# A change to a kernel

A Trainium2 kernel in raw Bass. Each change is traced through the code before it is run; then its result is given, and at the end why.

## The inputs

From the reference program:

~~~python
kernel_name = 'mk_conv_preact_d4_conv_nhwc128_r2_ac10bd'
~~~

The reference program's inputs, by name, type and shape:

~~~text
x: float32 [1, 192, 192, 64]
L0_conv_norm_w: float32 [64]
L0_conv_norm_b: float32 [64]
L0_conv_left_w: float32 [64, 64]
L0_conv_left_b: float32 [64]
L0_conv_right_w: float32 [64, 64]
L0_conv_right_b: float32 [64]
L0_conv_lgate_w: float32 [64, 64]
L0_conv_lgate_b: float32 [64]
L0_conv_rgate_w: float32 [64, 64]
L0_conv_rgate_b: float32 [64]
L0_conv_ogate_w: float32 [64, 64]
L0_conv_ogate_b: float32 [64]
L0_conv_ton_w: float32 [64]
L0_conv_ton_b: float32 [64]
L0_conv_out_w: float32 [64, 64]
L0_conv_out_b: float32 [64]
L1_conv_ln1_g: float32 [64]
L1_conv_ln1_b: float32 [64]
L1_conv_W_proj: float32 [64, 256]
L1_conv_W_gate: float32 [64, 64]
L1_conv_ln2_g: float32 [64]
L1_conv_ln2_b: float32 [64]
L1_conv_W_ab: float32 [64, 64]
L2_conv_ln_w: float32 [64]
L2_conv_ln_b: float32 [64]
L2_conv_w1: float32 [512, 64]
L2_conv_w2: float32 [64, 256]
L3_conv_mask: float32 [1, 192, 192]
L3_conv_norm_g: float32 [64]
L3_conv_norm_b: float32 [64]
L3_conv_norm_out_g: float32 [64]
L3_conv_norm_out_b: float32 [64]
L3_conv_Wa: float32 [64, 64]
L3_conv_ba: float32 [64]
L3_conv_Wb: float32 [64, 64]
L3_conv_bb: float32 [64]
L3_conv_Wga: float32 [64, 64]
L3_conv_bga: float32 [64]
L3_conv_Wgb: float32 [64, 64]
L3_conv_bgb: float32 [64]
L3_conv_Wo: float32 [64, 64]
L3_conv_bo: float32 [64]
L3_conv_Wgo: float32 [64, 64]
L3_conv_bgo: float32 [64]
~~~

## The kernel

This version passes the check below. Parts that the changes do not touch are left out, as marked.

~~~python
from contextlib import ExitStack
import numpy as np
import concourse.bass as bass
from concourse import mybir
F32 = mybir.dt.float32
BF16 = mybir.dt.bfloat16
ALU = mybir.AluOpType
ACT = mybir.ActivationFunctionType
AX = mybir.AxisListType
P = 128
N = 192
C = 64
U = 8
ROW = U * C
TILES = N * N // (P * U)
TILES_A = N // U
COLS = TILES * U
GROUPS = C // 2
QUARTERS = 4
GPQ = GROUPS // QUARTERS
GN_COUNT = float(N * N * 2)
# ... lines 22 to 28 left out
PROJ = 5 * C
BLK = 8
BLOCKS = C // BLK
B_SLOTS = 4
CHANNEL_PAIRS = BLK // 2
HID = 256
FP8_MAX = 448.0
SPLIT = float(2 ** 20)
SUBNORMAL = 1.5 * 2.0 ** 14
TRIANGLES = {0: 0, 1: 1, 3: 2}
# ... lines 39 to 48 stand in the diff
    first, start, end = t0 - max(leads), t0 + 2 - min(leads), t0 + n - min(leads)
    turns = 0
    def step(i, buffer, which):
        for lead, f, *ring in stages:
            if which(lead):
                t, m = i(lead), buffer + lead
                f(t, m % 2, m % RING) if ring else f(t, m % 2)
    def peeled(i):
        step(lambda lead: i + lead, i, lambda lead: t0 <= i + lead < t0 + n)
    for i in range(first, start):
        peeled(i)
    if turns:
        with eng.Fori(start, start + turn * (turns - 1) + 1, turn) as i:
            for j in range(turn):
                step(lambda lead: i + (j + lead), start + j, lambda lead: True)
    for i in range(start + turn * turns, end):
        peeled(i)
def wait_free(eng, semaphore, value):
    if not (isinstance(value, int) and value <= 0):
        eng.wait_ge(semaphore, value)
def build(nc, x_in, weights, biases, norms, mask, mlp_norm, w1, w2, out, layers=4):
    with ExitStack() as ctx:
# ... lines 71 to 78 left out
        work = sb("work", [P, 11264])
        def part(buf, lo, n, bufs=2):
            return buf[:, lo:lo + n * bufs].rearrange("p (b f) -> p b f", b=bufs)
        xin, _, _, xn, xnT = (part(work, 1024 * k, ROW) for k in range(5))
        normed = part(work, 1024, ROW, RING)
        sig = part(work, 6144, U * 3 * C)
        fold_ein = part(work, 6144, PROJ + C)
        w_out = work[:, 10368:10368 + 2 * C]
        b_rows = work[:, 0:B_SLOTS * BLK * N].rearrange("p (b s k n) -> p b s k n", b=B_SLOTS, s=2, k=BLK // 2)
# ... lines 88 to 96 stand in the diff
        h_magic = part(wide, 5120, ROW // 2).bitcast(BF16)
        q_in = part(wide, 6144, ROW // 2).bitcast(BF16)
        hidden = part(wide, 0, U * HID, RING)
        scaled = part(wide, 8192, U * HID)
# ... lines 101 to 104 left out
        q_hidT = part(work, 2048, U * HID // 2).bitcast(BF16).rearrange("p b (k n) -> p b k n", n=P)
        x_chan = part(work, 1024, ROW, RING)
        sigma, sigma_row = (part(work, 3072 + 2 * P * k, P) for k in range(2))
        w_centre, w_centre_scale = (work[:, 3584 + P * k:3584 + P * (k + 1)] for k in range(2))
# ... lines 109 to 117 stand in the diff
        ones = sb("ones", [P, P])
        half_power = sb("half_power", [P, U])
# ... lines 120 to 129 left out
        VAR, RSTD, SHIFT = range(3)
# ... lines 131 to 139 left out
        anchor = sb("anchor", [P, C])
        gn_mean = sb("gn_mean", [P, C])
        gn_rstd = sb("gn_rstd", [P, C])
        gn_s = sb("gn_s", [P, 8, GROUPS])
# ... lines 144 to 146 left out
        ps = ctx.enter_context(nc.psum_tensor("ps", [P, 8, 512], F32))
        T_BANK, SUM, SQ = 4, 6, 7
        PAIR_BANKS = (0, 2, 6)
# ... lines 150 to 197 left out
        x_loaded, gate_stored, xnew_stored, mres_loaded, qT_ready, hqT_ready = [
            (one, sem(f"sem_odd_{k}")) for k, one in enumerate((x_loaded, gate_stored, xnew_stored, mres_loaded, qT_ready, hqT_ready))]
        b_staged = [sem(f"sem_b_rows_{k}") for k in range(B_SLOTS)]
        res_loaded = [res_loaded] + [sem(f"sem_res_{k}") for k in range(1, RING)]
        x_whole = [sem(f"sem_whole_{k}") for k in range(len(WHOLE))]
        tri_before = {l: sum(k in TRIANGLES for k in range(l)) for l in range(5)}
        def x_base(l):
# ... lines 205 to 212 stand in the diff
            return (n - b) * (each // 2) + each
        def tile_landed(dmas, l, t, b, ring=2):
            each = 16 * dmas[l]
            return (t - b) * (each // ring) + (each + all_landed(dmas, l, ring))
# ... lines 217 to 228 left out
        def load_b_rows(eng, k, odd):
            for h in range(2):
                for side in range(2):
                    eng.dma_start(b_rows[64 * odd:64 * odd + 64, k % B_SLOTS, side, :, 96 * h:96 * h + 96],
                                  pairs[64 * h:64 * h + 64, side, k * BLK + odd:(k + 1) * BLK:2, N:COLS])\
                        .then_inc(b_staged[k % B_SLOTS], 16)
        block = ctx.enter_context(nc.Block())
        @block.sync
        def _(sp):
            def load_natural(dst, t, free0, signal):
                sp.dma_start(tokens(dst)[0:64], free0[0]).then_inc(signal, 16)
                sp.dma_start(tokens(dst)[64:P], free0[1]).then_inc(signal, 16)
# ... lines 241 to 250 left out
            def rows_of(buffer, pieces):
                size = P // len(pieces)
                return [(tokens(buffer[size * h:size * h + size]), piece) for h, piece in enumerate(pieces)]
# ... lines 254 to 259 left out
            def x_target(l, t, part_b):
                if l == LAST:
                    return [tokens(out[t])]
                if l == 0:
                    return lane_first_rows(t, part_b)
                return [tokens(x_mid[l - 1][t])]
# ... lines 266 to 271 left out
            def load_whole(k):
                lo, hi = WHOLE[k]
# ... lines 274 to 277 left out
            sp.dma_start(wbias[:], biases.partition_broadcast(P)).then_inc(s_params, 16)
            sp.dma_start(mlp_wb[:], mlp_norm.partition_broadcast(P)).then_inc(s_params, 16)
            sp.dma_start(mask_sb[:], mask).then_inc(s_params, 16)
            for k in range(1, len(WHOLE)):
                load_whole(k)
            def load_x(l, t, b, part_b):
                if l in TRIANGLES:
                    wait_free(sp, x_centred, input_base(l) + t - 1)
                else:
                    wait_free(sp, x_turned, t - 1)
                for dst, src in rows_of(xin[:, b, :], x_source(l, t, part_b)):
                    sp.dma_start(dst, src).then_inc(x_loaded[b], 16)
            def load_residual(l, q, t, r, part_b):
                wait_free(sp, xnew_ready, x_base(l) + t - 3)
                for dst, src in rows_of(xres[:, r, :], x_source(l, t, part_b)):
                    sp.dma_start(dst, src).then_inc(res_loaded[r], 16)
                sp.dma_start(gate[:, r, :], gate_dram[TILES * q + t]).then_inc(res_loaded[r], 16)
            def load_residual_mlp(l, t, b):
                wait_free(sp, xnew_ready, x_base(l) + t - 1)
                for dst, src in rows_of(xres_m[:, b, :], x_source(l, t, False)):
                    sp.dma_start(dst, src).then_inc(mres_loaded[b], 16)
            def transpose_q(t, b):
                sp.wait_ge(hq_ready, t + 1)
                sp.dma_start_transpose(q_all[:, t, :, :], q_in[:, b, :]).then_inc(qT_ready[b], 16)
            def transpose_hidden(t, b):
                sp.wait_ge(hid_q, 2 * (t + 1))
                wait_free(sp, mlp_out_ready, t - 1)
# ... lines 305 to 311 stand in the diff
                    for b in range(2):
                        sp.wait_ge(xnew_stored[b], all_landed(X_STORES, l))
                if l in TRIANGLES:
                    q = TRIANGLES[l]
                    def input_stages(part_b, t0):
                        return [(0, lambda t, b: load_x(l, t + t0, b, part_b))]
# ... lines 318 to 331 stand in the diff
                        return [(3, lambda t, b, r: load_residual(l, q, t + t0, r, part_b), RING),
                                (0, lambda t, b: store_x(l, t + t0, b, part_b))]
# ... lines 334 to 340 left out
            for b in range(2):
                sp.wait_ge(xnew_stored[b], all_landed(X_STORES, layers))
                sp.wait_ge(gate_stored[b], 8 * TILES * tri_before[layers])
        @block.gpsimd
        def _(pool):
            pool.memset(ident[:], 0.0).then_inc(s_const, 1)
            pool.memset(ones[:], 1.0).then_inc(s_const, 1)
# ... lines 348 to 353 left out
            def shift(src, r, b):
                wait_free(pool, sums_ready, r - 1)
                pool.tensor_tensor(tokens(shifted[:, b, :]), tokens(src), over_tokens(anchor[:]), ALU.subtract)\
                    .then_inc(shift_ready, 1)
            def group_rstd(l):
                pool.wait_ge(gn_var, l + 1)
                pool.tensor_tensor(gn_s[:, 6, 0:GPQ], gn_s[:, 7, 0:GPQ], half_power[:, 0:GPQ], ALU.pow).then_inc(gn_pow, 1)
            def centre(l, t, b, r):
                if isinstance(t, int) and t < FIRST:
                    return
                pool.wait_ge(x_loaded[b], tile_landed(X_LOADS, l, t, b))
# ... lines 365 to 370 left out
            def scale(l, t, b, r):
# ... lines 372 to 376 left out
            def token_rstd(l, side, t, b):
                n = tr_base(l, side) + t
                pool.wait_ge(var_ready, n + 1)
                wait_free(pool, xn_ready, n - 1)
                wait_free(pool, xn_act, n - 1)
                pool.tensor_tensor(ln_s[:, b, RSTD, :], ln_s[:, b, VAR, :], half_power[:, 0:U], ALU.pow)\
                    .then_inc(rstd_ready, 1)
            def update_mlp(l, t, b):
                pool.wait_ge(prod_ready, x_base(l) + t + 1)
                wait_free(pool, xnew_stored[b], tile_landed(X_STORES, l, t - 2, b))
# ... lines 387 to 396 stand in the diff
                pool.tensor_tensor(tokens(w_bias), over_tokens(mlp_wb[:, 1, :]), over_channels(ident[:, 0:U]), ALU.mult)                    .then_inc(h_weights, 1)
                pool.memset(w_centre, 0.0).then_inc(h_weights, 1)
# ... lines 399 to 403 left out
                pool.tensor_tensor(w_centre_scale.rearrange("p (e c) -> p e c", e=2), w_centre.rearrange("p (e c) -> p e c", e=2),
                                   mlp_wb[:, 0, :].unsqueeze(1).to_broadcast([P, 2, C]), ALU.mult).then_inc(h_weights, 1)
# ... lines 406 to 410 left out
            def hidden_full_scale(t, b, r):
                pool.wait_ge(hid_step, 3 * t + 2)
                pool.tensor_tensor(sg_all[:, t, :], amax_scale[:, r, :], sx2_all[:, t, :], ALU.mult).then_inc(sg_ready, 1)
            for l in range(layers):
# ... lines 415 to 417 left out
                if l in TRIANGLES:
                    q = TRIANGLES[l]
# ... lines 420 to 430 stand in the diff
                                    (-6, lambda t, b: update_mlp(l, t, b)),
                                    (-6, lambda t, b: shift_new(l, t, b))])
        @block.vector
        def _(dve):
# ... lines 435 to 441 stand in the diff
                                        apply_absolute_value=True), 1)
                chain(dve.tensor_reduce(wscale[:, 0, 4:5], wq_raw[:, 512:768], AX.X, ALU.max,
                                        apply_absolute_value=True), 2)
                chain(dve.tensor_scalar(wscale[:, 1, :], wscale[:, 0, :], 1e-12, 1.0 / FP8_MAX, ALU.max, ALU.mult), 3)
                chain(dve.reciprocal(wscale[:, 2, :], wscale[:, 1, :]), 4)
# ... lines 447 to 456 stand in the diff
                    dve.tensor_scalar(wq_y[:, j * P:(j + 1) * P], wq_q[:, j * P:(j + 1) * P], wscale[:, 1, j:j + 1], None, ALU.mult)
                dve.tensor_copy(wq_y[:, 2 * P:4 * P], wq_q[:, 2 * P:4 * P])
                chain(dve.tensor_scalar(wq_y[:, 512:768], wq_q[:, 512:768], wscale[:, 1, 4:5], None, ALU.mult), 9)
            def split_weights():
                dve.wait_ge(s_quant_pe, 1)
# ... lines 462 to 470 left out
            def scale_weights(q, tmp):
                dve.tensor_scalar(tmp[:, 0:PROJ], wfold[:, q, 0:PROJ], nrm_d[:, q, 0:1], None, ALU.mult)
                dve.tensor_scalar(tmp[:, PROJ:], wfold[:, q, PROJ:], nrm_d[:, q, 1:2], None, ALU.mult).then_inc(s_fold, 1)
                dve.tensor_scalar(wfold[:, q, 0:PROJ], wfold[:, q, 0:PROJ], nrm[:, q, 0:1], ROOT_C, ALU.mult, ALU.mult)
                dve.tensor_scalar(wfold[:, q, PROJ:], wfold[:, q, PROJ:], nrm[:, q, 2:3], ROOT_C, ALU.mult, ALU.mult).then_inc(s_fold, 1)
            def fold_biases(q, bank, tmp, steps):
                dve.wait_ge(s_fold_pe, q + 1)
                dve.tensor_tensor(tmp, ps[:, bank, 0:PROJ + C], wbias[:, q, :], ALU.add).then_inc(s_fold, 1)
                dve.wait_ge(s_fold, steps)
                dve.scalar_tensor_tensor(out=wfold[:, q, :], in0=tmp, scalar=ROOT_C / C, in1=wfold[:, q, :],
                                         op0=ALU.mult, op1=ALU.add).then_inc(s_fold, 1)
            def moments_of_input(k):
                lo, hi = WHOLE[k]
                dve.wait_ge(x_whole[k], 16)
                flat = x_all[:, lo:hi, :].rearrange("p t (u g e) -> p (t u) g e", u=U, e=2)
# ... lines 486 to 513 stand in the diff
            dve.tensor_scalar(mlp_wb[:, 0, :], mlp_wb[:, 0, :], ROOT_C, None, ALU.mult)
            dve.tensor_tensor(nrm_d[:], nrm[:, :, 1:4:2], nrm[:, :, 0:3:2], ALU.subtract).then_inc(s_fold, 1)
            dve.wait_ge(s_fold, 1)
# ... lines 517 to 534 stand in the diff
                    step(dve.tensor_tensor(gn_s[:, 3, :], gn_s[:, 2, :], gn_s[:, 2, :], ALU.mult), 3)
                    step(dve.scalar_tensor_tensor(out=gn_s[:, 4, :], in0=gn_s[:, 1, :], scalar=1.0 / GN_COUNT, in1=gn_s[:, 3, :],
                                                  op0=ALU.mult, op1=ALU.subtract), 4)
                    step(dve.tensor_scalar(gn_s[:, 5, :], gn_s[:, 4, :], 0.0, GN_EPS, ALU.max, ALU.add), 5)
                for k in range(QUARTERS):
# ... lines 540 to 547 stand in the diff
                                           mean, ALU.add), 6)
                if l in TRIANGLES:
                    for t in range(FIRST):
# ... lines 551 to 556 left out
                dve.tensor_copy(gn_rstd[:].rearrange("p (g e) -> p g e", e=2),
                                ps[:, 0, 0:GROUPS].unsqueeze(2).to_broadcast([P, GROUPS, 2])).then_inc(gn_ready, 1)
                if l not in TRIANGLES:
# ... lines 560 to 562 left out
                    dve.scalar_tensor_tensor(out=gn_pair[:, 1, :, :], in0=twice(gn_mean[:]), scalar=-1.0, in1=twice(gn_rstd[:]),
                                             op0=ALU.mult, op1=ALU.mult).then_inc(gn_doubled, 1)
                    dve.wait_ge(column_spread, 1)
                    dve.tensor_copy(gn_column[:], ps[:, COLUMN_BANK, 0:2]).then_inc(column_ready, 1)
            def centre(l, t, b, r):
                dve.wait_ge(x_loaded[b], tile_landed(X_LOADS, l, t, b))
# ... lines 569 to 606 left out
            def normalise(l, side, dst, t, b, r):
                n = tr_base(l, side) + t
                src = ln_source(side, t, r)
                dve.wait_ge(shift_step, n + 1)
                if l in TRIANGLES:
                    wait_free(dve, xnT_psum, tr_base(l, side) + t + 1 - dst.shape[1])
                for u in range(DVE_TOKENS[l, side]):
                    last = dve.tensor_scalar(dst[:, r % dst.shape[1], u * C:(u + 1) * C], src(u), small(b, RSTD)[:, u:u + 1],
                                             small(b, SHIFT)[:, u:u + 1], ALU.mult, ALU.add)
                last.then_inc(xn_ready, 1)
# ... lines 617 to 622 left out
            def store_pair(l, pair, t, b):
                q = TRIANGLES[l]
                n = PAIRS * (TILES * q + t) + pair
                bank = PAIR_BANKS[n % 3]
                u0 = 2 * pair
                dst = pairs[:].rearrange("p s c n -> p (s c) n")
# ... lines 629 to 633 left out
                if l == 3:
                    for u in range(2):
                        last = dve.scalar_tensor_tensor(
# ... lines 637 to 639 left out
                else:
                    last = dve.tensor_tensor(dst[:, :, bass.ds(t * U + u0, 2)].rearrange("p k u -> p u k"),
                                             ps[:, bank:bank + 2, 0:VALUES], gates[:, u0:u0 + 2, 0:2 * C], ALU.mult)
                last.then_inc(pair_stored, 1)
            def move_products(q, k):
                for j in range(1, CHANNEL_PAIRS, 2):
                    dve.wait_ge(chan_done, CHANNEL_PAIRS * (BLOCKS * q + k) + j + 1)
                    dve.tensor_copy(pairs[:, 0, k * BLK + 2 * j:k * BLK + 2 * j + 2, :], ps[:, 2 * j:2 * j + 2, 0:COLS]).then_inc(z_dve, 1)
            def gated(l, t, b, r):
                q = TRIANGLES[l]
                dve.wait_ge(out_ready, TILES * q + t + 1)
                dve.wait_ge(res_loaded[r], tile_landed(RES_LOADS, l, t, r, RING))
# ... lines 652 to 661 stand in the diff
                    last = dve.bn_stats(stats[:, b, k, :],
                                        ps[:, CENTRED_BANK + b, 2 * k * C:(2 * k + 2) * C].rearrange("p (e c) -> p c e", e=2))
                last.then_inc(h_moments_ready, 1)
            def h_var(t, b):
                dve.wait_ge(h_moments_ready, t + 1)
                dve.tensor_scalar(var_all[:, t, :], of_stats(b, 2), C * LN_EPS, None, ALU.add).then_inc(h_var_ready, 1)
# ... lines 668 to 671 left out
            def h_clip(t, b):
                dve.wait_ge(h_step, 4 * t + 1)
                dve.scalar_tensor_tensor(out=tok[:, 1, :], in0=sigma[:, b, 0:U], scalar=1e-12, in1=tok[:, 0, :],
                                         op0=ALU.mult, op1=ALU.max).then_inc(h_step, 1)
            def h_scale(t, b):
                dve.wait_ge(h_step, 4 * t + 2)
                dve.tensor_scalar(sx_all[:, t, :], tok[:, 1, :], 1.0 / FP8_MAX, None, ALU.mult).then_inc(h_step, 1)
# ... lines 679 to 702 left out
            def hidden_product(pp, t, b, r):
# ... lines 704 to 706 left out
                bank = 2 * (pp % 2)
# ... lines 708 to 742 left out
            def mlp_update(l, t, b):
                dve.wait_ge(mlp_out_ready, t + 1)
                dve.wait_ge(sg_ready, t + 1)
                wait_free(dve, xnew_ready, x_base(l) + t - 1)
                dve.wait_ge(mres_loaded[b], landed(16, t, b))
                dve.tensor_tensor(tokens(prod_m[:, b, :]), tokens(ps[:, O_BANK, :]),
                                  sg_all[:, bass.ds(t, 1), :].rearrange("p o u -> p (o u)").unsqueeze(2).to_broadcast([P, U, C]),
                                  ALU.mult).then_inc(prod_ready, 1)
            for l in range(layers):
# ... lines 752 to 755 left out
                if l in TRIANGLES:
                    q = TRIANGLES[l]
                    output_weights(q)
                    pipeline(dve, [(3, lambda t, b, r: ln_moments(l, 0, t, b, r), RING),
# ... lines 760 to 763 left out
                                   (2, lambda t, b, r: normalise(l, 0, xn, t, b, r), RING),
                                   (0, lambda t, b: store_pair(l, 2, t, b)),
                                   (0, lambda t, b: store_pair(l, 3, t, b))])
# ... lines 767 to 783 stand in the diff
                                   (0, h_clip), (2, h_var),
                                   (0, h_scale), (-1, h_add), (0, h_inverse), (-1, h_round), (0, h_rescale)])
# ... lines 786 to 788 left out
                    pair = lambda pp: (0, lambda t, b, r: hidden_product(pp, t, b, r), RING)
                    round_ = lambda half: (-3, lambda t, b: hidden_round(half, t, b))
                    add = lambda half: (-3, lambda t, b: hidden_add(half, t, b))
# ... lines 792 to 797 left out
        def _(act):
            def square(r, b):
                act.wait_ge(shift_ready, r + 1)
                wait_free(act, sums_ready, r - 1)
                act.activation(squares[:, b, :], shifted[:, b, :], ACT.Square).then_inc(sq_ready, 1)
# ... lines 803 to 809 left out
            HALF_ONE, HALF_TWO, BOTH = (0,), (1,), (0, 1)
            def normalise(l, side, dst, dst_used, t, b, r, halves=BOTH):
                n = tr_base(l, side) + t
                if 0 in halves:
                    act.wait_ge(shift_step, n + 1)
                    dst_used(t)
                    if side:
                        apart()
                first = DVE_TOKENS[l, side]
                middle = (first + U) // 2
                for u in range(first if 0 in halves else middle, U if 1 in halves else middle):
                    if side == 0:
                        src = normed[:, r, u * C:(u + 1) * C]
                    else:
                        src = pairs[:, 0, :, bass.ds(t * U + u, 1)].rearrange("p c o -> p (c o)")
                    last = act.activation(dst[:, r % dst.shape[1], u * C:(u + 1) * C], src, ACT.Identity,
                                          scale=ln_s[:, b, RSTD, u:u + 1], bias=ln_s[:, b, SHIFT, u:u + 1])
                if 1 in halves:
                    last.then_inc(xn_act, 1)
            def gates(q, pair, t, b):
# ... lines 830 to 835 left out
                bank = PAIR_BANKS[n % 3]
# ... lines 837 to 863 left out
            def relu(pp, t, b):
# ... lines 865 to 867 left out
                bank = 2 * (pp % 2)
                act.activation(relu_a[:, pp % 2, :].rearrange("p (u f) -> p u f", f=HID),
                               ps[:, bank:bank + 2, 0:HID], ACT.Relu).then_inc(relu_ready, 1)
# ... lines 871 to 878 left out
            def hidden_abs(half, t, b):
                part_ = slice(half * HALF * HID, (half + 1) * HALF * HID)
                act.wait_ge(hid_scaled, 2 * t + half + 1)
                act.activation(magic[:, b, part_], scaled[:, b, part_], ACT.Abs, scale=SPLIT).then_inc(hid_abs, 1)
            for l in range(layers):
                if l in TRIANGLES:
                    q = TRIANGLES[l]
                    xn_transposed = lambda side: lambda t: wait_free(act, xnT_psum, tr_base(l, side) + t - (1, 3)[side])
# ... lines 887 to 894 left out
                    act.wait_ge(pair_stored, PAIRS * TILES * (q + 1))
                    for k in range(B_SLOTS):
# ... lines 897 to 913 stand in the diff
                    act.activation(sx2_all[:], sx_all[:], ACT.Square).then_inc(h_squared, 1)
                    pair = lambda pp: (0, lambda t, b: relu(pp, t, b))
                    scale = lambda half: (-2, lambda t, b, r: hidden_scale(half, t, b, r), RING)
                    absolute = lambda half: (-2, lambda t, b: hidden_abs(half, t, b))
# ... lines 918 to 924 stand in the diff
            def add_to_sums(t, r, b, which=(SUM, SQ)):
                pe.wait_ge(sq_ready, r + 1)
                first = isinstance(t, int) and t == 0
                end = isinstance(t, int) and t == TILES - 1
                for bank in which:
                    src = shifted if bank == SUM else squares
                    last = pe.matmul(ps[:, bank, :], ones[:], src[:, b, :], start=first, stop=end, skip_group_check=True)
                if SQ in which:
                    last.then_inc(sums_ready, 1)
            def sum_bias_products(bank, tmp):
# ... lines 935 to 943 stand in the diff
                    pe.transpose(ps[:, 2, j * P:(j + 1) * P], wq_y[:, j * P:(j + 1) * P], ident[:])
                for j in range(2):
                    last = pe.transpose(ps[:, 3, j * C:(j + 1) * C], wq_y[0:C, 512 + j * P:512 + (j + 1) * P], ident[0:C, 0:C])
                last.then_inc(s_quant_pe, 1)
            def transpose_xn(l, side, t, b, r):
                m = tr_base(l, side) + t
                src = xn_out[:, r, :] if side else xn[:, b, :]
                pe.wait_ge(xn_ready, tr_base(l, side) + t + 1)
                pe.wait_ge(xn_act, tr_base(l, side) + t + 1)
                wait_free(pe, xnT_ready, m - 1)
                for k in range(PAIRS):
                    last = pe.transpose(ps[:, T_BANK + b, k * P:(k + 1) * P], src[:, k * P:(k + 1) * P], ident[:])
                last.then_inc(xnT_psum, 1)
# ... lines 957 to 967 left out
            def multiply(q, k):
# ... lines 969 to 974 left out
                def done(c, last):
# ... lines 976 to 1069 left out
            def mlp_out(l, half, t, b):
                if half == 0:
                    pe.wait_ge(hqT_ready[b], 16 * (t // 2 + 1))
                    wait_free(pe, prod_ready, x_base(l) + t)
# ... lines 1074 to 1081 left out
            for l in range(layers):
                pe.wait_ge(gn_picked, l + 1)
                pe.matmul(ps[:, 0, 0:GROUPS], ones[:], gn_roots[:], start=True, stop=True).then_inc(gn_spread, 1)
                if l in TRIANGLES:
# ... lines 1086 to 1088 left out
                    pipeline(pe, [(0, lambda t, b: project(l, 0, t, b)),
                                  (0, lambda t, b: project(l, 1, t, b)),
                                  (1, lambda t, b, r: transpose_xn(l, 0, t, b, r), RING),
                                  (0, lambda t, b: project(l, 2, t, b)),
# ... lines 1093 to 1109 stand in the diff
                    for k in range(2):
                        last = pe.matmul(ps[:, COLUMN_BANK, k:k + 1], gn_pair[:, k, :, :].rearrange("p e c -> p (e c)"), ident[:, 0:1],
                                         start=True, stop=True)
                    last.then_inc(column_spread, 1)
# ... lines 1114 to 1120 stand in the diff
    rest = a.shape[2:]
    part_a = a[:, :P].reshape(TILES_A, U, P, *rest).swapaxes(1, 2)
    part_b = a[:, P:].reshape(2, TILES - TILES_A, U, N - P, *rest)
    part_b = np.moveaxis(part_b, (0, 3), (1, 2)).reshape(TILES - TILES_A, P, U, *rest)
    return np.ascontiguousarray(np.concatenate([part_a, part_b]))
def image_of(tiles):
    part_a = tiles[:TILES_A].swapaxes(1, 2).reshape(N, P, C)
    part_b = tiles[TILES_A:].reshape(TILES - TILES_A, 2, N - P, U, C)
    part_b = np.moveaxis(part_b, (1, 2), (0, 3)).reshape(N, N - P, C)
    return np.ascontiguousarray(np.concatenate([part_a, part_b], axis=1))
def kernel(**inputs):
# ... lines 1132 to 1144 left out
    w1 = a["L2_conv_w1"].reshape(4, P, 1, C)
# ... lines 1146 to 1162 left out
~~~

## The check

Each version is built for the chip and then run in the instruction-level simulator with its race detector on. The run must end, and the outputs must be finite and agree with the reference within bounds. A version can fail by a data race, a semaphore race, a deadlock, NaN or inf, wrong values, a read of memory that it has not written, or a refusal by the build. The simulator fills memory that was never written with NaN and refuses most reads of bytes that still belong to an earlier tile.

## Change 1, to the kernel above

~~~diff
--- before.py
+++ after.py
@@ -39,10 +39,11 @@
 LAST = 3
 FIRST = 2
 RING = 4
-IN_COUNT = 72.0
+PARTS = {0: (9, 9, 9, 9), 1: (9, 9, 9, 6, 3), 2: (9, 9, 9, 6, 3)}
+KEPT = 18
 WHOLE = [(9 * k, 9 * k + 9) for k in range(4)]
 X_LOADS, RES_LOADS, X_STORES = (1, 2, 1, 1), (2, 3, 0, 2), (2, 1, 1, 1)
-DVE_TOKENS = {(0, 0): 3, (0, 1): 2, (1, 0): 3, (1, 1): 2, (2, 0): 1, (3, 0): 2, (3, 1): 2}
+DVE_TOKENS = {(0, 0): 3, (0, 1): 1, (1, 0): 3, (1, 1): 1, (2, 0): 1, (3, 0): 2, (3, 1): 2}
 def pipeline(eng, stages, n=TILES, t0=0):
     leads = [stage[0] for stage in stages]
     turn = RING if any(len(stage) > 2 for stage in stages) else 2
@@ -88,9 +89,9 @@
         xres, gate = part(work, 0, ROW, RING), part(work, 8192, ROW, RING)
         xn_out = part(work, 2048, ROW, RING)
         xnew, shifted, squares = (part(work, 5120 + 1024 * k, ROW) for k in range(3))
-        in_stats = work[:, 6144:6144 + 4 * GROUPS * 6].rearrange("p (k g s) -> p k g s", k=4, g=GROUPS)
-        in_far, in_far2 = (work[:, 7168 + 256 * k:7168 + 256 * (k + 1)].rearrange("p (g j) -> p g j", g=GROUPS) for k in range(2))
-        in_sums = work[:, 7680:7680 + 2 * GROUPS].rearrange("p (k g) -> p k g", k=2)
+        in_stats = work[:, 6144:6144 + 5 * GROUPS * 6].rearrange("p (k g s) -> p k g s", k=5, g=GROUPS)
+        in_far, in_far2 = (work[:, 7168 + 320 * k:7168 + 320 * (k + 1)].rearrange("p (g k e) -> p g k e", g=GROUPS, e=2) for k in range(2))
+        in_sums = work[:, 7808:7808 + 2 * GROUPS].rearrange("p (k g) -> p k g", k=2)
         x_all = pairs[:].rearrange("p a c n -> p (a c n)")[:, 0:TILES * ROW].rearrange("p (t f) -> p t f", t=TILES)
         wide = pairs[:].rearrange("p a c n -> p (a c n)")
         h_scaled, h_added = (part(wide, 1024 * k, ROW) for k in range(2))
@@ -109,9 +110,10 @@
         w_bias = work[:, 3840:3840 + ROW]
         gn_pair = work[:, 4352:4352 + 4 * C].rearrange("p (k e c) -> p k e c", k=2, e=2)
         xres_m, prod_m = part(work, 8192, ROW), part(wide, 17408 + TILES * ROW, ROW)
-        wq_raw, wq_y, wq_magic, wq_added, wq_q = (wide[:, 28672 + 768 * k:28672 + 768 * (k + 1)] for k in range(5))
-        w_rest = wide[:, 28672 + 768 * 5:28672 + 768 * 5 + 640]
-        fold_tmp = part(wide, 24576, PROJ + C)
+        wq_raw, wq_y, wq_magic, wq_added, wq_q = (work[:, 6144 + 768 * k:6144 + 768 * (k + 1)] for k in range(5))
+        w_rest = wide[:, 33152:33152 + 640]
+        fold_tmp = part(wide, 33792, PROJ + C)
+        x_kept = wide[:, 18432:18432 + KEPT * ROW].rearrange("p (t f) -> p t f", t=KEPT)
         rows_all = lambda k: wide[:, 26624 + TILES * U * k:26624 + TILES * U * (k + 1)].rearrange("p (t u) -> p t u", t=TILES)
         ident = sb("ident", [P, P])
         wbias = sb("wbias", [P, 3, PROJ + C])
@@ -205,8 +207,8 @@
             return TILES * l
         def input_base(l):
             return TILES * TRIANGLES[l]
-        def sum_base(l):
-            return TILES * l
+        def new_tile(l, t):
+            return x_kept[:, t % KEPT, :] if l < 2 else xnew[:, t % 2, :]
         def tr_base(l, side):
             return TILES * (2 * TRIANGLES[l] + side)
         def landed(each, n, b):
@@ -305,7 +307,7 @@
                 sp.dma_start_transpose(q_hidT[:, b, :, :], q_hid[:, b, :]).then_inc(hqT_ready[b], 16)
             def store_x(l, t, b, part_b):
                 sp.wait_ge(xnew_ready, x_base(l) + t + 1)
-                for src, dst in rows_of(xnew[:, b, :], x_target(l, t, part_b)):
+                for src, dst in rows_of(new_tile(l, t), x_target(l, t, part_b)):
                     sp.dma_start(dst, src).then_inc(xnew_stored[b], 16)
             for l in range(layers):
                 if l:
@@ -318,14 +320,15 @@
                     by_part(input_stages, l == 1)
                     sp.wait_ge(pair_stored, PAIRS * TILES * (q + 1))
                     for k in range(BLOCKS):
+                        if l == 1 and k == B_SLOTS:
+                            for b in range(2):
+                                sp.wait_ge(gate_stored[b], 8 * TILES * (q + 1))
+                            sp.dma_start(wq_raw[:, 0:512], w1).then_inc(wq_loaded, 16)
+                            sp.dma_start(wq_raw[0:C, 512:768], w2).then_inc(wq_loaded, 16)
                         if k >= B_SLOTS:
                             sp.wait_ge(chan_done, CHANNEL_PAIRS * (BLOCKS * q + k - B_SLOTS + 1))
                         load_b_rows(sp, k, 0)
                     sp.wait_ge(chan_done, CHANNEL_PAIRS * BLOCKS * (q + 1))
-                    if l == 1:
-                        sp.wait_ge(wq_cleared, 1)
-                        sp.dma_start(wq_raw[:, 0:512], w1).then_inc(wq_loaded, 16)
-                        sp.dma_start(wq_raw[0:C, 512:768], w2).then_inc(wq_loaded, 16)
                     for b in range(2):
                         sp.wait_ge(gate_stored[b], 8 * TILES * (q + 1))
                     def output_stages(part_b, t0):
@@ -387,10 +390,9 @@
                 pool.tensor_tensor(xnew[:, b, :], prod_m[:, b, :], xres_m[:, b, :], ALU.add).then_inc(xnew_ready, 1)
             def shift_new(l, t, b):
                 pool.wait_ge(xnew_ready, x_base(l) + t + 1)
-                if l == 0 and t == 0:
-                    pool.wait_ge(s_fold_pe, 3)
+                if t == 0:
                     pool.wait_ge(anchor_ready, 1)
-                shift(xnew[:, b, :], sum_base(l) + t, b)
+                shift(xnew[:, b, :], t, b)
             def mlp_weights():
                 pool.wait_ge(out_ready, 2 * TILES)
                 pool.memset(work[:, 3072:3072 + 2 * P], 0.0).then_inc(h_weights, 1)
@@ -420,11 +422,11 @@
                     pipeline(pool, [(4, lambda t, b, r: scale(l, t, b, r), RING),
                                     (5, lambda t, b, r: centre(l, t, b, r), RING),
                                     (3, lambda t, b: token_rstd(l, 0, t, b))])
-                    tail = [] if l == LAST else [(0, lambda t, b: shift_new(l, t, b))]
                     if l == 1:
-                        pool.wait_ge(chan_done, CHANNEL_PAIRS * BLOCKS * (q + 1))
-                        pool.memset(wq_raw[:, 512:768], 0.0).then_inc(wq_cleared, 1)
-                    pipeline(pool, [(4, lambda t, b: token_rstd(l, 1, t, b))] + tail)
+                        for b in range(2):
+                            pool.wait_ge(gate_stored[b], 8 * TILES * (q + 1))
+                        pool.memset(wq_raw[C:P, 512:768], 0.0).then_inc(wq_cleared, 1)
+                    pipeline(pool, [(4, lambda t, b: token_rstd(l, 1, t, b))])
                 else:
                     pipeline(pool, [(2, h_sigma)])
                     pipeline(pool, [(-2, hidden_full_scale, RING),
@@ -435,7 +437,8 @@
             def chain(ins, n):
                 ins.then_inc(s_quant, 1)
                 dve.wait_ge(s_quant, n)
-            def quantise_weights():
+            def scale_rows():
+                dve.wait_ge(wq_cleared, 1)
                 w1_rows = lambda ap: ap[:, 0:512].rearrange("p (k c) -> p k c", k=4)
                 dve.wait_ge(wq_loaded, 32)
                 chain(dve.tensor_reduce(wscale[:, 0, 0:4], w1_rows(wq_raw)[:, :, 0:C], AX.X, ALU.max,
@@ -447,10 +450,12 @@
                 for j in range(4):
                     dve.tensor_scalar(wq_y[:, j * P:(j + 1) * P], wq_raw[:, j * P:(j + 1) * P], wscale[:, 2, j:j + 1], None, ALU.mult)
                 chain(dve.tensor_scalar(wq_y[:, 512:768], wq_raw[:, 512:768], wscale[:, 2, 4:5], None, ALU.mult), 5)
+            def round_rows():
                 dve.wait_ge(s_quant_abs, 1)
                 chain(dve.tensor_scalar(wq_magic, wq_magic, SUBNORMAL, None, ALU.max), 6)
                 chain(dve.tensor_tensor(wq_added, wq_magic, wq_y, ALU.add), 7)
                 chain(dve.tensor_tensor(wq_q, wq_magic, wq_added, ALU.subtract), 8)
+            def merge_scales():
                 dve.tensor_tensor(wscale[:, 1, 0:2], wscale[:, 1, 0:2], wscale[:, 1, 2:4], ALU.mult).then_inc(s_wscale, 1)
                 dve.wait_ge(s_wscale, 1)
                 for j in range(2):
@@ -486,28 +491,53 @@
                 for g in range(GROUPS):
                     last = dve.bn_stats(in_stats[:, k, g, :], flat[:, :, g, :])
                 last.then_inc(in_moments, 1)
-            def sums_of_input():
-                parts = in_stats[:].rearrange("p k g (e s) -> p g k e s", s=3)
-                each = lambda what: parts[:, :, :, :, what]
-                four = lambda ap: ap.rearrange("p g (k e) -> p g k e", k=4)
-                dve.wait_ge(in_moments, 4)
-                dve.tensor_reduce(in_sums[:, 0, :], each(1), AX.XY, ALU.add).then_inc(in_step, 1)
-                dve.wait_ge(in_summed, 1)
-                dve.tensor_scalar(gn_s[:, 2, :], ps[:, 0, 0:GROUPS], 1.0 / (P * 8), None, ALU.mult).then_inc(in_step, 1)
-                dve.wait_ge(in_step, 2)
-                for k in range(4):
-                    last = dve.tensor_tensor(four(in_far)[:, :, k, :], parts[:, :, k, :, 1],
+            def moments_of_new(l, k, g):
+                lo = sum(PARTS[l + 1][:k])
+                hi = lo + PARTS[l + 1][k]
+                if g == 0:
+                    dve.wait_ge(xnew_ready, x_base(l) + hi)
+                flat = x_kept[:, lo % KEPT:lo % KEPT + hi - lo, :].rearrange("p t (u g e) -> p (t u) g e", u=U, e=2)
+                last = dve.bn_stats(in_stats[:, k, g, :], flat[:, :, g, :])
+                if g == GROUPS - 1:
+                    last.then_inc(in_moments, 1)
+            def beside_update(l, t):
+                if l == 0 and t == 9:
+                    dve.wait_ge(s_fold_pe, 3)
+                if l == 0 and t in (4, 6):
+                    k = t // 2 - 2
+                    fold_biases(k + 1, 2 + k, fold_tmp[:, k, :], 10 + 2 * k)
+                if l < 2:
+                    k, start, step = (0, 9, 4) if t < 18 else (1, 18, 4) if t < 27 else (2, 27, 6) if t < 33 else (3, 33, 11)
+                    for g in range(step * (t - start), min(step * (t - start + 1), GROUPS)):
+                        if g >= 0:
+                            moments_of_new(l, k, g)
+            def sums_of_parts(n):
+                sizes = PARTS[n]
+                parts = in_stats[:, 0:len(sizes), :, :].rearrange("p k g (e s) -> p g k e s", s=3)
+                far, far2 = (ap[:, :, 0:len(sizes), :] for ap in (in_far, in_far2))
+                done = 7 * n
+                dve.wait_ge(in_moments, sum(len(PARTS[k]) for k in range(n + 1)))
+                for k, size in enumerate(sizes):
+                    last = dve.tensor_scalar(far[:, :, k, :], parts[:, :, k, :, 1], float(U * size), None, ALU.mult)
+                last.then_inc(in_step, 1)
+                dve.wait_ge(in_step, done + 1)
+                dve.tensor_reduce(in_sums[:, 0, :], far, AX.XY, ALU.add).then_inc(in_step, 1)
+                dve.wait_ge(in_summed, 2 * n + 1)
+                dve.tensor_scalar(gn_s[:, 2, :], ps[:, 0, 0:GROUPS], 1.0 / GN_COUNT, None, ALU.mult).then_inc(in_step, 1)
+                dve.wait_ge(in_step, done + 3)
+                for k in range(len(sizes)):
+                    last = dve.tensor_tensor(far[:, :, k, :], parts[:, :, k, :, 1],
                                              gn_s[:, 2, :].unsqueeze(2).to_broadcast([P, GROUPS, 2]), ALU.subtract)
                 last.then_inc(in_step, 1)
-                dve.wait_ge(in_step, 3)
-                dve.tensor_tensor(in_far2[:], in_far[:], in_far[:], ALU.mult).then_inc(in_step, 1)
-                dve.wait_ge(in_step, 4)
-                for k in range(4):
-                    last = dve.scalar_tensor_tensor(out=four(in_far)[:, :, k, :], in0=four(in_far2)[:, :, k, :], scalar=IN_COUNT,
+                dve.wait_ge(in_step, done + 4)
+                dve.tensor_tensor(far2, far, far, ALU.mult).then_inc(in_step, 1)
+                dve.wait_ge(in_step, done + 5)
+                for k, size in enumerate(sizes):
+                    last = dve.scalar_tensor_tensor(out=far[:, :, k, :], in0=far2[:, :, k, :], scalar=float(U * size),
                                                     in1=parts[:, :, k, :, 2], op0=ALU.mult, op1=ALU.add)
                 last.then_inc(in_step, 1)
-                dve.wait_ge(in_step, 5)
-                dve.tensor_reduce(in_sums[:, 1, :], in_far[:], AX.X, ALU.add).then_inc(in_step, 1)
+                dve.wait_ge(in_step, done + 6)
+                dve.tensor_reduce(in_sums[:, 1, :], far, AX.XY, ALU.add).then_inc(in_step, 1)
             moments_of_input(0)
             moments_of_input(1)
             dve.wait_ge(s_params, 16 * 5)
@@ -517,18 +547,18 @@
             scale_weights(0, fold_tmp[:, 0, :])
             moments_of_input(2)
             moments_of_input(3)
-            sums_of_input()
+            sums_of_parts(0)
             def group_norm(l):
                 base = 6 * l
                 def step(ins, k):
                     ins.then_inc(gn_step, 1)
                     dve.wait_ge(gn_step, base + k)
-                if l == 0:
-                    dve.wait_ge(in_summed, 2)
+                if l < 3:
+                    dve.wait_ge(in_summed, 2 * (l + 1))
                     dve.tensor_scalar(gn_s[:, 5, :], ps[:, 1, 0:GROUPS], 1.0 / GN_COUNT, GN_EPS, ALU.mult, ALU.add).then_inc(gn_step, 5)
-                    dve.wait_ge(gn_step, 5)
+                    dve.wait_ge(gn_step, base + 5)
                 else:
-                    dve.wait_ge(sums_ready, sum_base(l))
+                    dve.wait_ge(sums_ready, TILES)
                     dve.tensor_reduce(gn_s[:, 0, :], ps[:, SUM, :].rearrange("p (u g e) -> p g u e", u=U, e=2), AX.XY, ALU.add)
                     step(dve.tensor_reduce(gn_s[:, 1, :], ps[:, SQ, :].rearrange("p (u g e) -> p g u e", u=U, e=2), AX.XY, ALU.add), 1)
                     step(dve.tensor_scalar(gn_s[:, 2, :], gn_s[:, 0, :], 1.0 / GN_COUNT, None, ALU.mult), 2)
@@ -540,8 +570,7 @@
                     last = dve.tensor_copy(gn_s[32 * k:32 * k + 32, 7, 0:GPQ], gn_s[32 * k:32 * k + 32, 5, GPQ * k:GPQ * (k + 1)])
                 last.then_inc(gn_var, 1)
                 mean = gn_s[:, 2, :].unsqueeze(2).to_broadcast([P, GROUPS, 2])
-                if l == 0:
-                    dve.tensor_copy(anchor[:].rearrange("p (g e) -> p g e", e=2), mean).then_inc(anchor_ready, 1)
+                if l < 3:
                     step(dve.tensor_copy(gn_mean[:].rearrange("p (g e) -> p g e", e=2), mean), 6)
                 else:
                     step(dve.tensor_tensor(gn_mean[:].rearrange("p (g e) -> p g e", e=2), anchor[:].rearrange("p (g e) -> p g e", e=2),
@@ -652,10 +681,10 @@
                 dve.tensor_tensor(gate[:, r, :], ps[:, b, :], gate[:, r, :], ALU.mult).then_inc(prod_ready, 1)
             def update(l, t, b, r):
                 dve.wait_ge(prod_ready, x_base(l) + t + 1)
-                wait_free(dve, xnew_stored[b], tile_landed(X_STORES, l, t - 2, b))
-                if l != LAST:
-                    wait_free(dve, shift_ready, sum_base(l) + t - 1)
-                dve.tensor_tensor(xnew[:, b, :], gate[:, r, :], xres[:, r, :], ALU.add).then_inc(xnew_ready, 1)
+                ahead = KEPT if l < 2 else 2
+                if t >= ahead:
+                    dve.wait_ge(xnew_stored[b], tile_landed(X_STORES, l, t - ahead, b))
+                dve.tensor_tensor(new_tile(l, t), gate[:, r, :], xres[:, r, :], ALU.add).then_inc(xnew_ready, 1)
             def h_moments(t, b):
                 dve.wait_ge(centred_ready, t + 1)
                 for k in range(PAIRS):
@@ -767,17 +796,22 @@
                     dve.wait_ge(pair_stored, PAIRS * TILES * (q + 1))
                     for k in range(BLOCKS):
                         move_products(q, k)
+                        if l == 1 and 4 <= k < 7:
+                            (scale_rows, round_rows, merge_scales)[k - 4]()
                         if l == 0 and k in (2, 4):
                             scale_weights(k // 2, fold_ein[:, k // 2 - 1, :])
                     dve.wait_ge(z_act, CHANNEL_PAIRS // 2 * BLOCKS * (q + 1))
                     dve.wait_ge(z_dve, CHANNEL_PAIRS // 2 * BLOCKS * (q + 1))
                     pipeline(dve, layer_norm(l, 1, xn_out, 3, [(0, lambda t, b, r: gated(l, t, b, r), RING),
-                                                                (0, lambda t, b, r: update(l, t, b, r), RING)]))
-                    if l == 0:
-                        for k in range(2):
-                            fold_biases(k + 1, 2 + k, fold_tmp[:, k, :], 10 + 2 * k)
+                                                                (0, lambda t, b, r: update(l, t, b, r), RING),
+                                                                (0, lambda t, b: beside_update(l, t))]))
+                    if l < 2:
+                        for g in range(GROUPS):
+                            moments_of_new(l, 4, g)
+                        sums_of_parts(l + 1)
                     if l == 1:
-                        quantise_weights()
+                        dve.tensor_copy(anchor[:].rearrange("p (g e) -> p g e", e=2),
+                                        gn_s[:, 2, :].unsqueeze(2).to_broadcast([P, GROUPS, 2])).then_inc(anchor_ready, 1)
                 else:
                     split_weights()
                     pipeline(dve, [(0, h_amax), (2, h_moments),
@@ -897,17 +931,16 @@
                         load_b_rows(act, k, 1)
                     for k in range(BLOCKS):
                         move_products(q, k)
+                        if l == 1 and k == 4:
+                            act.wait_ge(s_quant, 5)
+                            act.activation(wq_magic, wq_y, ACT.Abs, scale=SPLIT).then_inc(s_quant_abs, 1)
                         if k + B_SLOTS < BLOCKS:
                             act.wait_ge(chan_done, CHANNEL_PAIRS * (BLOCKS * q + k + 1))
                             load_b_rows(act, k + B_SLOTS, 1)
-                    tail = [] if l == LAST else [(-1, lambda t, b: square(sum_base(l) + t, b))]
                     act.wait_ge(z_dve, CHANNEL_PAIRS // 2 * BLOCKS * (q + 1))
                     act.wait_ge(z_act, CHANNEL_PAIRS // 2 * BLOCKS * (q + 1))
                     pipeline(act, [(1, lambda t, b: evacuate_xnT(tr_base(l, 1) + t, t, b, out_ready, TILES * q + t - 1)),
-                                   (3, lambda t, b, r: normalise(l, 1, xn_out, xn_transposed(1), t, b, r), RING)] + tail)
-                    if l == 1:
-                        act.wait_ge(s_quant, 5)
-                        act.activation(wq_magic, wq_y, ACT.Abs, scale=SPLIT).then_inc(s_quant_abs, 1)
+                                   (3, lambda t, b, r: normalise(l, 1, xn_out, xn_transposed(1), t, b, r), RING)])
                 else:
                     pipeline(act, [(-1, h_abs), (4, evacuate_channels, RING), (1, evacuate_sigma)])
                     act.wait_ge(h_step, 4 * TILES)
@@ -918,7 +951,7 @@
                     pipeline(act, [pair(0), scale(0),
                                    pair(1), absolute(0),
                                    pair(2), scale(1),
-                                   pair(3), absolute(1), (-6, lambda t, b: square(sum_base(l) + t, b))])
+                                   pair(3), absolute(1), (-6, lambda t, b: square(t, b))])
         @block.tensor
         def _(pe):
             pe.wait_ge(s_const, 6)
@@ -935,9 +968,11 @@
                 pe.matmul(ps[:, bank, 0:PROJ + C], ones[0:C, :], tmp[0:C, :], start=True, stop=True).then_inc(s_fold_pe, 1)
             pe.wait_ge(s_fold, 2)
             sum_bias_products(2, fold_tmp[:, 0, :])
-            for k in range(2):
-                pe.wait_ge(in_step, (1, 6)[k])
-                pe.matmul(ps[:, k, 0:GROUPS], ones[:], in_sums[:, k, :], start=True, stop=True).then_inc(in_summed, 1)
+            def total_moments(n):
+                for k in range(2):
+                    pe.wait_ge(in_step, 7 * n + (2, 7)[k])
+                    pe.matmul(ps[:, k, 0:GROUPS], ones[:], in_sums[:, k, :], start=True, stop=True).then_inc(in_summed, 1)
+            total_moments(0)
             def transpose_weights():
                 pe.wait_ge(s_quant, 9)
                 for j in range(4):
@@ -1093,17 +1128,20 @@
                                   (0, lambda t, b: project(l, 3, t, b))])
                     for k in range(BLOCKS):
                         multiply(q, k)
+                    if l == 1:
+                        pe.wait_ge(z_act, CHANNEL_PAIRS // 2 * BLOCKS * 2)
+                        pe.wait_ge(z_dve, CHANNEL_PAIRS // 2 * BLOCKS * 2)
+                        transpose_weights()
                     if l == 0:
                         pe.wait_ge(s_fold, 9)
                         pe.wait_ge(z_act, CHANNEL_PAIRS // 2 * BLOCKS)
                         pe.wait_ge(z_dve, CHANNEL_PAIRS // 2 * BLOCKS)
                         for k in range(2):
                             sum_bias_products(2 + k, fold_ein[:, k, :])
-                    tail = [] if l == LAST else [(-2, lambda t, b: add_to_sums(t, sum_base(l) + t, b))]
                     pipeline(pe, [(0, lambda t, b: project_out(l, t, b)),
-                                  (1, lambda t, b, r: transpose_xn(l, 1, t, b, r), RING)] + tail)
-                    if l == 1:
-                        transpose_weights()
+                                  (1, lambda t, b, r: transpose_xn(l, 1, t, b, r), RING)])
+                    if l < 2:
+                        total_moments(l + 1)
                 else:
                     pe.wait_ge(h_weights, 6)
                     pe.wait_ge(gn_doubled, 2)
@@ -1114,7 +1152,7 @@
                     pipeline(pe, [(4, turn_x), (3, centred, RING), (1, turn_sigma), (1, weighted, RING), (1, biased)])
                     pair = lambda pp: (0, lambda t, b: hidden_layer(pp, t, b))
                     out_half = lambda half: (-5, lambda t, b: mlp_out(l, half, t, b))
-                    sums = lambda bank: (-7, lambda t, b: add_to_sums(t, sum_base(l) + t, b, (bank,)))
+                    sums = lambda bank: (-7, lambda t, b: add_to_sums(t, t, b, (bank,)))
                     pipeline(pe, [pair(0), sums(SUM), pair(1), out_half(0),
                                   pair(2), sums(SQ), pair(3), out_half(1)])
 def tiles_of(a):
~~~

### Trace

1. The hunks in order.
- Constants: `PARTS`, `KEPT = 18`, fewer DVE tokens on side 1.
- `in_stats`, `in_far` and `in_far2` grow inside `work`, and `in_sums` moves.
- `wq_*` moves from `wide` to `work[6144..9984)`. `w_rest` moves to wide 33152, `fold_tmp` to 33792, and `x_kept` is new at wide 18432.
- `new_tile` replaces `sum_base`, and `store_x` uses it.
- SP loads `wq_raw` at block 4 of layer 1.
- Pool: `shift_new` runs only in layer 2, and `wq_cleared` comes earlier on partitions C:P.
- DVE: the quantisation is split in three. `moments_of_new`, `beside_update` and `sums_of_parts` are new, and `group_norm` changes for l<3. `update` writes `new_tile`. The anchor is set at the end of layer 1.
- ACT: the Abs moves to block 4, and the squares leave layers 0 and 1.
- PE: `total_moments(n)` is new, and `transpose_weights` moves before `project_out`.

2. Address map in fp32 elements. `pairs` holds 2·64·288 = 36864, with side 1 at 18432 and up. `x_kept` is 18432..27648, `w_rest` 33152..33792, `fold_tmp` 33792..34560. All of these fit and are disjoint from one another.
In `work`: `b_rows` 0..6144, `sig` 6144..9216, `in_stats` 6144..7104, `in_far` 7168..7488, `in_far2` 7488..7808, `in_sums` 7808..7872. Then `wq_raw` 6144, `wq_y` 6912, `wq_magic` 7680, `wq_added` 8448, `wq_q` 9216..9984. The `gate` ring is 8192 + 512r, so gate[2] is 9216..9728 and gate[3] is 9728..10240.

3. Is `t` an integer in `t % KEPT` and in `if l == 0 and t == 9`? `turns = 0`, so the `Fori` branch is never taken and every step is peeled. All t are Python integers.

4. Slots of `x_kept`. Update(18) rewrites slot 0. Part 0 (tiles 0..8) is read at t = 9..16, four groups a trip, 32 in all. Part 1 (slots 9..17) is read at t = 18..25, before update(27). Part 2 (tiles 18..26, slots 0..8) is read at t = 27..32. Part 3 (tiles 27..32, slots 9..14) is read at t = 33..35 with 11 a trip. Part 4 (tiles 33..35, slots 15..17) follows the loop. The store of tile t-18 is awaited by `tile_landed(X_STORES, l, t - ahead, b)`, and 18 is even, so the parity agrees. Side 1 of `pairs` is free by then: DVE has waited on both final `z_dve` and `z_act`, which follow `chan_done`.

5. Counts of `in_step`. Per n: scale 1, reduce 2, mean 3, difference 4, square 5, combine 6, reduce 7. PE waits `7 * n + (2, 7)[k]`. `in_summed` rises by two a layer, and the waits are 2n+1 and 2(l+1). `in_moments` totals 4, 9, 14, matching `len(PARTS[k])`. GN_COUNT 73728 equals 128·288·2, so the weighted mean is consistent.

6. Layer 3 statistics. `sums_ready` rises only in layer 2, 36 times, and the wait is `TILES`. The anchor is written after `sums_of_parts(2)` and is signalled by `anchor_ready`. Pool waits on it at t = 0. The numbers agree.

7. Layer 0 overlays. `fold_ein` 6144..6912 is read by PE in `sum_bias_products`, while `in_stats` writes there from t = 9. The line `if l == 0 and t == 9: dve.wait_ge(s_fold_pe, 3)` orders the two. `fold_tmp` is written at t = 4 and 6, outside `x_kept`.

8. Early quantisation, its start. SP waits `gate_stored` for both buffers and earlier `pair_stored`, so `sig` is finished with before `wq_raw` lands. Pool's memset waits only on `gate_stored`. The last sigmoids depend on PSUM banks rotating by three, whose waits are left out, so that order is not settled by printed lines. DVE waits `wq_cleared` and `wq_loaded`. ACT's Abs waits `s_quant` 5, issued by DVE after its own block 4, and DVE's round waits `s_quant_abs` after block 5. There is no cycle.

9. Early quantisation, its end. Could the residual loads of layer 1 reach the `gate` ring while `wq_*` is in use? SP's gate is `sp.wait_ge(chan_done, CHANNEL_PAIRS * BLOCKS * (q + 1))`, that is 64, then `gate_stored`. Then `load_residual` runs with lead 3, so tiles 0, 1 and 2 are loaded before the first `store_x`. The wait `xnew_ready >= x_base(l) + t - 3` for t = 0..2 asks for nothing beyond earlier layers. Thus `sp.dma_start(gate[:, r, :], ...)` writes 9216..9728 at t = 2.

10. What orders DVE's use of those bytes before `chan_done` 64? DVE runs move_products(4), scale, move(5), round, move(6), merge, move(7). `round_rows` (reads and writes of 7680..9984) precedes move(6). PE's block 7 must reuse banks 2j..2j+1, which move(6) frees through `z_dve`, so round is ordered.
`merge_scales` comes after move(6). It reads `wq_q[:, j * P:(j + 1) * P]` (9216..9472), `wq_q[:, 2 * P:4 * P]` (9472..9728) and `wq_q[:, 512:768]` (9728..9984). PE's block 7 needs the bank releases of block 6 only. DVE's next `z_dve` increment after merge is move(7), and that waits `chan_done` 4·15+2 = 62, then 64, so it is downstream of PE's block 7. The eight banks cover the four pairs of a block, so the 64th pair does not need move(7).

11. Does anything else tie SP to merge? PE waits `s_quant` 9 in `transpose_weights`, but that is after `multiply(q, 7)` and its `chan_done`. SP never waits on `s_quant`, `s_quant_pe` or `z_dve` in the printed lines of this stretch. `store_x(0)` would be ordered through `project_out`, but it is issued after the t = 2 load. The SBUF page of the Trainium skill says DMA and engine ports are separate, so no port arbitration holds the load back. Hence the DMA write of gate[2] and the DVE reads of `wq_q` are unordered. The middle lines of `multiply` are left out, yet no wait there on move(7) could precede the block that feeds it.

12. Remaining overlays in layer 1. `in_stats` part 4 (6912..7104) and `in_far` overlap `wq_y`, which PE transposes read. Those transposes precede `project_out` on PE, whose completions, in program order by the TensorE page of the Trainium skill, gate the updates, so that overlap is ordered. Banks 2 and 3 keep the transposes until `split_weights`, and `project_out` feeds banks 0 and 1.

13. Weighing. Counts, slots and statistics hold. The one fault found is the gate[2] load, and gate[3] after it, against `merge_scales` reading `wq_q`. Block 7 of PE takes time, so the bytes may well survive, but no semaphore orders the two accesses and a race detector that follows semaphores reports them. The forecast is a data race in the output stage of layer 1.

Verdict before the run: it fails with a data race (chance of passing: 27 in 100).

### Result

The version failed with a data race.

~~~text
RaceCondition: Single-core race (core 0)
WRITE(work) without proper synchronization with prior op READ(work) which is DVE instruction #1678, but this WRITE is only synchronized with DVE instructions through #1676. The current op is SDMA packets on HWDGE queue of SP (qSPDynamicHW) engines 0,1,2,3,4,5,6,7,8,9,10,11,12,13,14,15 (#335 on engine 0).
Prior Instruction I-6185 : DVE TensorScalarPtr wait:S[sem_7]>=1 out=[dt.float32@work_set+6912:[[11264, 128], [1, 128]]] in=[dt.float32@work_set+9216:[[11264, 128], [1, 128]], dt.float32@wscale_set+5:[[15, 128], [1, 1]]] op0=AluOpType.mult reverse0=False op1=AluOpType.bypass reverse1=False apply_transpose=False is_tensor_scalar_addr=False is_scalar_tensor_tensor=False is_tensor_tensor_scan=False negate_second_output=False 
Current Instruction I-548 :  SP DMACopy out=[dt.float32@work_set+9216:[[11264, 128], [1, 512]]] in=[dt.float32@gate_dram_set+2490368:[[512, 128], [1, 512]]] queue=qSPDynamicHW mode=Copy oob_is_err=True cce_op=AluOpType.bypass single_packet=False ant_dge_precooked=True  update:S[sem_res_2]+=16
~~~

## Trying a fix

Steps 9 to 11 found it: I-548 is SP's gate[2] load at work+9216, I-6185 merge_scales' read there. SP needs `s_quant` 9. The same slip in counting: `xnew_stored` waits 18 tiles back also admit later stores' increments, so each store must follow the landing two tiles back.

~~~diff
--- before.py
+++ after.py
@@ -307,4 +307,5 @@
                 sp.dma_start_transpose(q_hidT[:, b, :, :], q_hid[:, b, :]).then_inc(hqT_ready[b], 16)
             def store_x(l, t, b, part_b):
+                wait_free(sp, xnew_stored[b], tile_landed(X_STORES, l, t - 2, b))
                 sp.wait_ge(xnew_ready, x_base(l) + t + 1)
                 for src, dst in rows_of(new_tile(l, t), x_target(l, t, part_b)):
@@ -330,4 +331,6 @@
                         load_b_rows(sp, k, 0)
                     sp.wait_ge(chan_done, CHANNEL_PAIRS * BLOCKS * (q + 1))
+                    if l == 1:
+                        sp.wait_ge(s_quant, 9)
                     for b in range(2):
                         sp.wait_ge(gate_stored[b], 8 * TILES * (q + 1))
~~~

`s_quant` 9 is raised by the last instruction of `merge_scales`, after the reads of `wq_q`, and that work needs no residual load, so SP cannot deadlock on it. The store wait names only increments already issued and uses the count the kernel had before. The remaining risk is a later overlay in layer 1 or 2, such as `x_kept` or `in_stats`, that this race hid. Chance of passing: 80 in 100.

The patched version passed the check.

The pass confirms the `s_quant` wait closes the report, and gate[3] with it. Both waits went in together, but the first store is issued after the loads of gate[2] and gate[3], so the store wait cannot order those loads. The store wait was not tested alone; the failing run went through layer 0 without reporting that count. It gives up overlap of same-parity stores in layers 0 and 1 and is redundant in layers 2 and 3. "each store must follow" is too strong: a semaphore per slot would also serve. Nor is it "the same slip in counting": the reported race came from a missing wait on `merge_scales`, not from a count that other increments could fill. The patched version was not run on a chip.

## Why change 1 failed

The rule is that a write must be ordered after the prior read. By the Trainium skill's overview, engines synchronise only through semaphores, so a chip could lose second-layer or first-layer weights as well; that is not run. In the earlier kernel `wq_q` lay in `wide`, apart from `gate`, and the residual loads had nothing of it to overwrite.

The trace in hindsight. The fault was reached; steps 9 to 11 decided it. The recounts hold: 62 and 64, 9216..9728, 73728, 4/9/14. Step 9 undercounts: "tiles 0, 1 and 2 are loaded before the first `store_x`"; the lead-3 stage is listed first, so tile 3 goes out before it too. Step 10's bank release and step 12's ordering rest on left-out lines of `multiply` and `project_out`; the message bears out the first, and the patched version passes with nothing added for the second. The pass also shows that the checker accepts Pool's early memset, doubted in step 8. Step 4 takes the wait on tile t-18 as enough; stores in between raise the same semaphore, so the count alone did not prove that landing. Neither run reported this, and the patched version orders the stores.

To carry over. When scratch moves under a ring that DMA prefetches, compare the prefetch's waits with the last read or write of the scratch; a count raised by PE does not cover VectorE work placed after the last copy that PE waits for.
